# A change to a kernel

A Trainium2 kernel in Tile. Each change is traced through the code before it is run; then its result is given, and at the end why.

## The inputs

The reference program's inputs, by name, type and shape:

~~~text
x: float32 [16, 128, 256]
ctx_512: float32 [16, 128, 128]
itok_BxS2xS_0_7: int32 [16, 128, 128]
L0_attn_Wq: float32 [256, 256]
L0_attn_bq: float32 [256]
L0_attn_Wk: float32 [256, 256]
L0_attn_bk: float32 [256]
L0_attn_Wv: float32 [256, 256]
L0_attn_bv: float32 [256]
L0_attn_Wo: float32 [256, 256]
L0_attn_bo: float32 [256]
L0_xattn_proj_in: float32 [8, 512, 256]
L0_xattn_proj_out: float32 [8, 256, 512]
L0_ffn_weight: float32 [256, 256]
~~~

## The kernel

This version passes the check below.

~~~python
import math
from contextlib import ExitStack
import concourse.bass as bass
import concourse.tile as tile
from concourse import mybir
from concourse.bass import ts
from concourse.masks import make_identity
from concourse._compat import with_exitstack
F32 = mybir.dt.float32
BF16 = mybir.dt.bfloat16
I32 = mybir.dt.int32
AF = mybir.ActivationFunctionType
ALU = mybir.AluOpType
AX = mybir.AxisListType
P = 128
MASKED = -1e30
TAKEN = -3e38
MAGIC = 12582912.0
def view(ap, offset, dims):
    return bass.AP(ap.tensor, ap.offset + offset, [ap.ap[0], *dims])
@with_exitstack
def decoder_kernel(ctx: ExitStack, tc: tile.TileContext, i: dict, out: bass.AP):
    nc = tc.nc
    NB, S, D = 16, 128, 256
    NH, DH, TOPK = 16, 16, 32
    E, DFF = 8, 512
    SIZES = (1, 1, 2, 2, 2, 2, 2, 2, 2)
    SUBS = (1, 2, 2, 2, 2, 2, 2, 2, 2)
    HALF = S // 2
    FIRST = [sum(SIZES[:t]) for t in range(len(SIZES))]
    NT = len(SIZES)
    TB = max(SIZES)
    T = TB * S
    DC = D // P
    FIRST_UNITS = DC * SUBS[0]
    FC = DFF // P
    HC = NH // DC
    HG = HC // 2
    NQ = S // 32
    SCALE = 1.0 / (DH ** 0.5)
    const = ctx.enter_context(tc.tile_pool(name="const", bufs=1))
    wts = ctx.enter_context(tc.tile_pool(name="wts", bufs=1))
    b1 = ctx.enter_context(tc.tile_pool(name="b1", bufs=1))
    b2 = ctx.enter_context(tc.tile_pool(name="b2", bufs=2))
    b3 = ctx.enter_context(tc.tile_pool(name="b3", bufs=3))
    PS = bass.MemoryType.PSUM
    ps = ctx.enter_context(tc.tile_pool(name="ps", bufs=4, space=PS))
    psh = ctx.enter_context(tc.tile_pool(name="psh", bufs=2, space=PS))
    pso = ctx.enter_context(tc.tile_pool(name="pso", bufs=2, space=PS))
    ctx.enter_context(tc.manual_schedule(engines={e.engine for e in (nc.tensor, nc.vector, nc.scalar, nc.gpsimd)}))
    def psum(name, dtype=F32):
        return ps.tile([P, 512], dtype, tag="ps", name=name)
    def early(t, name, pool):
        if t > 3:
            return psum(name)
        if pool is psh:
            return pool.tile([P, 2, T], F32, tag="ph", name=name).rearrange("p w s -> p (w s)")
        return pool.tile([P, 512], F32, tag="po", name=name)
    def tokens(t):
        return slice(FIRST[t] * S, (FIRST[t] + SIZES[t]) * S)
    def load_T(t, q):
        xT = b3.tile([P, DC, T], F32, tag="xT", name=f"xT{t}")
        q.dma_start(xT[:, :, : SIZES[t] * S], i["xT"][:, tokens(t)].rearrange("(c p) s -> p c s", p=P))
        return xT
    def load_half(xT, t):
        src = i["xT"][:, : 2 * S].rearrange("(c p) (b h s) -> h c p b s", p=P, b=2, h=2)
        for c in range(DC):
            nc.sync.dma_start(view(xT[:, c], t * HALF, [[S, 2], [1, HALF]]), src[t, c])
    def load_x(t):
        x = b3.tile([P, TB, D], F32, tag="x", name=f"x{t}")
        if t < 2:
            for b in range(2):
                nc.sync.dma_start(x[ts(b, HALF), 0], i["x"][b * S + t * HALF : b * S + (t + 1) * HALF, :])
        else:
            nc.sync.dma_start(x[:, : SIZES[t]], i["x"][tokens(t), :].rearrange("(b p) d -> p b d", p=P))
        return x
    def load(t, q):
        return load_T(t, q), load_x(t)
    def load_gates(t):
        n, bs = SIZES[t], slice(FIRST[t], FIRST[t] + SIZES[t])
        w = b3.tile([P, TB, S], F32, tag="ctx", name=f"ctx{t}")
        k = b3.tile([P, TB, S], I32, tag="tok", name=f"tok{t}")
        for a, name in ((w, "ctx_512"), (k, "itok")):
            if t < 2:
                nc.sync.dma_start(
                    a[:, 0].rearrange("k (b s) -> k b s", b=2), i[name][:2, :, ts(t, HALF)].rearrange("b k s -> k b s")
                )
            else:
                nc.sync.dma_start(a[:, :n], i[name][bs].rearrange("b k s -> k b s"))
        return w, k
    def weight(name, loads):
        w = wts.tile([P, DC, D], F32, tag=name, name=name)
        src = i[name].rearrange("(c p) o -> p c o", p=P)
        for q, cols in loads:
            q.dma_start(w[:, :, cols], src[:, :, cols])
        return w
    wqT = weight("WqT", [(nc.scalar, ts(0, P))])
    xT0 = b3.tile([P, DC, T], F32, tag="xT", name="xT0")
    load_half(xT0, 0)
    wkT = weight("WkT", [(nc.sync, ts(0, P))])
    bq = const.tile([P, DC], F32, name="bq")
    bk = const.tile([P, DC], F32, name="bk")
    nc.scalar.dma_start(bq, i["bq"])
    nc.scalar.dma_start(bk, i["bk"])
    nc.scalar.preload_act_table_set("natural_log_exp_and_others")
    for w, name in ((wqT, "WqT"), (wkT, "WkT")):
        nc.sync.dma_start(w[:, :, ts(1, P)], i[name].rearrange("(c p) o -> p c o", p=P)[:, :, ts(1, P)])
    load_half(xT0, 1)
    loaded = xT0, load_x(0)
    wvT = weight("WvT", [(nc.sync, slice(0, D))])
    next_loaded = xT0, load_x(1)
    bo = const.tile([P, D], F32, name="bo")
    nc.sync.dma_start(bo, i["bo"].partition_broadcast(P))
    third_loaded = load(2, nc.sync)
    bv = const.tile([P, DC], F32, name="bv")
    with nc.allow_non_contiguous_dma(reason="one row"):
        nc.sync.dma_start(bv, i["bv"].rearrange("(c p) -> p c", p=P))
    woT = weight("WoT", [(nc.sync, slice(0, D))])
    wf = wts.tile([P, DC, D], F32, tag="Wf", name="Wf")
    nc.sync.dma_start(wf, i["Wf"].rearrange("(c p) o -> p c o", p=P))
    gates0 = load_gates(0)
    hada = wts.tile([P, P], F32, name="hada")
    w_in = wts.tile([P, E, DC, DFF], F32, name="w_in")
    w_out = wts.tile([P, E, FC, D], F32, name="w_out")
    def load_experts(es):
        for e in es:
            nc.sync.dma_start(w_in[:, e], i["w_in"][e].rearrange("(c p) d -> p c d", p=P))
            nc.sync.dma_start(w_out[:, e], i["w_out"][e].rearrange("(c p) d -> p c d", p=P))
    hm8 = const.tile([P, HC], F32, name="hm8")
    nc.gpsimd.memset(hm8, 1.0)
    for base, step in ((0, 1), (DH - 1, -1)):
        nc.gpsimd.affine_select(
            out=hm8, in_=hm8, compare_op=ALU.is_ge, fill=0.0, base=base, pattern=[[-DH * step, HC]],
            channel_multiplier=step,
        )
    hmask = const.tile([P, HG], F32, name="hmask")
    nc.gpsimd.tensor_tensor(hmask, hm8[:, :HG], hm8[:, HG:], ALU.add)
    cm4 = b2.tile([P, S], F32, tag="junk", name="cm4").rearrange("p (h k) -> p h k", h=HG)
    nc.gpsimd.memset(cm4, 0.0)
    nc.gpsimd.affine_select(
        out=cm4, in_=cm4, compare_op=ALU.is_ge, fill=MASKED, base=0, pattern=[[-32, HG], [-1, 32]], channel_multiplier=1
    )
    nc.gpsimd.affine_select(
        out=cm4, in_=cm4, compare_op=ALU.is_ge, fill=0.0, base=0, pattern=[[-32, HG], [0, 32]], channel_multiplier=1
    )
    cmask = const.tile([P, 32], F32, name="cmask")
    ident = const.tile([P, P], F32, name="ident")
    make_identity(nc, ident)
    ident16 = const.tile([P, P], BF16, name="ident16")
    nc.gpsimd.tensor_copy(ident16, ident)
    def buffers(shape, n, name):
        return [const.tile(shape, F32, name=f"{name}{k}") for k in range(n)]
    kTs = buffers([P, TB, 2, S], 5, "kT")
    pTs = buffers([P, HC, S], 2, "pT")
    vms = buffers([P, NH // 2, 3 * DH], 6, "vm")
    qblks = buffers([P, TB, NQ, HG, 32], 4, "qblk")
    def odd(vm):
        return vm[:, :, DH : 2 * DH]
    zero = const.tile([P, 1], F32, name="zero")
    nc.vector.memset(zero, 0.0)
    mask16 = b1.tile([P, TB, D], BF16, tag="qi", name="mask16").rearrange("p b d -> p (b d)")[:, : 3 * P]
    nc.vector.memset(mask16, 0.0)
    for z in (kTs[0][:, :, :, :HALF], kTs[1][:, :, :, :HALF]):
        nc.vector.memset(z, 0.0)
    nc.vector.tensor_reduce(cmask, cm4.rearrange("p h k -> p k h"), AX.X, ALU.add)
    for at, step in ((32, HALF), (2 * P, 32)):
        nc.gpsimd.tensor_copy(
            view(mask16, at, [[step, 4], [1, 32]]), cmask.unsqueeze(1).to_broadcast([P, 4, 32])
        )
    for z in (odd(vms[0]), odd(vms[1])):
        nc.vector.memset(z, 0.0)
    nc.vector.memset(pTs[0], 0.0)
    for z in (
        kTs[0][:, :, :, HALF:], qblks[0][:, 1], kTs[1][:, :, :, HALF:], qblks[1][:, 1],
        kTs[2], qblks[2], kTs[3], qblks[3], kTs[4],
    ):
        nc.gpsimd.memset(z, 0.0)
    def zeros_later(zs):
        for z in zs:
            nc.scalar.copy(z, zero.unsqueeze(2).to_broadcast(list(z.shape)))
    ROW = 640
    PLACE = {(0, 3): 0, (1, 3): 128, (0, 2): 256, (0, 0): 352, (1, 2): 384, (1, 0): 480, (0, 1): 512, (1, 1): 576}
    BLOCKS = [(0, 0), (1, 0), (0, 1), (1, 1), (0, 2), (1, 2), (0, 3), (1, 3)]
    WHOLE = [(PLACE[g, j], 32 * (j + 1)) for g, j in BLOCKS], 2, [(0, 352), (384, 256)], [(6, 2), (2, 2), (4, 2), (0, 2)]
    EARLY = [(2 * P + 32 * k, 32) for k in range(4)] + [(HALF * k, HALF) for k in range(4)], 4, [(0, 2 * P)], [(4, 4), (0, 4)]
    LATE = [(256, 96), (352, 96), (0, P), (P, P)], 0, [(0, 448)], [(2, 2), (0, 2)]
    NEWTON = 0.5 ** (1 / 3)
    eps = const.tile([P, 1], F32, name="eps")
    nc.vector.memset(eps, 1e-5)
    log_n = const.tile([P, 1], F32, name="log_n")
    nc.vector.memset(log_n, math.log(NEWTON))
    def root_begin(mv, n, name, eng):
        var = b2.tile([P, TB], F32, tag="var", name=f"var_{name}")[:, :n]
        eng.tensor_scalar(var, mv[:, :n, 1], 1e-5, None, ALU.add)
        rstd = b2.tile([P, TB], F32, tag="rstd", name=f"rstd_{name}")[:, :n]
        nc.scalar.activation(rstd, mv[:, :n, 1], AF.Ln, bias=eps)
        nc.scalar.activation(rstd, rstd, AF.Exp, scale=-0.5, bias=log_n)
        return var, rstd
    def root_end(var, rstd, n, eng):
        for b in range(n):
            r = rstd[:, b : b + 1]
            eng.tensor_scalar(var[:, b : b + 1], var[:, b : b + 1], r, r, ALU.mult, ALU.mult)
            eng.tensor_scalar(r, var[:, b : b + 1], 1.5 / NEWTON, r, ALU.subtract, ALU.mult)
    def norm(dst, src, name, eng=nc.gpsimd):
        n = src.shape[1]
        mv = b2.tile([P, TB, 2], F32, tag="mv", name=f"mv_{name}")
        for b in range(n):
            st = b2.tile([P, 6], F32, tag="st", name=f"st_{name}_{b}")
            nc.vector.bn_stats(st, src[:, b])
            nc.vector.bn_aggr(mv[:, b], st)
        var, rstd = root_begin(mv, n, name, eng)
        yield
        if name[0] == "e":
            yield
        root_end(var, rstd, n, eng)
        if eng is nc.gpsimd:
            yield
        for b in range(n):
            nc.vector.tensor_scalar(
                dst[:, b], src[:, b], mv[:, b, 0:1], rstd[:, b : b + 1], ALU.subtract, ALU.mult
            )
    def queries_keys(t, c, xT):
        n = SIZES[t]
        pps = [early(t, f"pqk{t}_{c}", psh).rearrange("p (w s) -> p w s", w=2)] * 2
        if (t, c) == (0, 0):
            pps = [pps[0], psum("pk").rearrange("p (w s) -> p w s", w=2)]
        for j, w in enumerate((wqT, wkT)):
            for cc in range(DC):
                nc.tensor.matmul(
                    pps[j][:, j, : n * S], w[:, cc, ts(c, P)],
                    view(xT[:, cc], t * HALF, [[S, 2], [1, HALF]]) if t < 2 else xT[:, cc], start=cc == 0, stop=cc == DC - 1
                )
        k = (max(t, 1) - 1) * DC + c
        kT, qblk = kTs[k % len(kTs)], qblks[k % len(qblks)]
        if t < 2:
            qblk = qblk.rearrange("p b m h q -> p (b m) h q")
        parts, n = (slice(t * HALF, (t + 1) * HALF), 2) if t < 2 else (slice(0, S), n)
        blocks = slice(NQ * t, NQ * (t + 1))
        m = 2 if t < 2 else NQ
        ins = None
        if (t, c) == (0, 0):
            for h in range(HG):
                nc.vector.tensor_scalar(
                    qblk[:, blocks, h], pps[0][:, 0, :S].rearrange("p (m q) -> p m q", q=32),
                    bq[:, c : c + 1], hmask[:, h : h + 1], ALU.add, ALU.mult,
                )
        else:
            qT = b2.tile([P, TB, S], F32, tag="qT", name=f"qT{t}_{c}").rearrange("p b s -> p (b s)")[:, : n * m * 32]
            ins = nc.scalar.activation(qT, pps[0][:, 0, : n * m * 32], AF.Identity, bias=bq[:, c : c + 1])
        for g in range(2):
            rows = ts(g, 64)
            ins = nc.scalar.activation(
                kT[rows, :n, g, parts], pps[1][rows, 1, : n * m * 32].rearrange("p (b s) -> p b s", b=n), AF.Identity,
                bias=bk[rows, c : c + 1],
            )
        if (t, c) == (0, 1):
            for h in range(HG):
                src = qT.rearrange("p (m q) -> p m q", q=32)
                if h % 2:
                    nc.scalar.activation(qblk[:, blocks, h], src, AF.Copy, scale=hmask[:, h : h + 1])
                else:
                    ins = nc.gpsimd.tensor_scalar(qblk[:, blocks, h], src, hmask[:, h : h + 1], None, ALU.mult)
        elif t == 1:
            for h in range(HC):
                ins = nc.sync.dma_start(
                    qblk[ts(h, DH), blocks, h % HG], qT[ts(h, DH)].rearrange("p (m q) -> p m q", q=32)
                )
        elif t > 1:
            for h in range(HC):
                ins = nc.sync.dma_start(
                    qblk[ts(h, DH), :n, :, h % HG].rearrange("p b m q -> p (b m) q"),
                    qT[ts(h, DH)].rearrange("p (b m q) -> p (b m) q", b=n, q=32),
                )
        return qblk, kT, ins
    def values(t, xT, x):
        for b in range(SIZES[t] if t else 2):
            pv = early(t, f"pv{t}_{b}", pso)
            for c in range(DC):
                nc.tensor.matmul(pv[:, :D], xT[:, c, ts(b, S)], wvT[:, c], start=c == 0, stop=c == DC - 1)
            ins = nc.scalar.copy(
                view(vms[(FIRST[t] + b) % len(vms)], 0, [[3 * DH, 8], [2 * DH, 2], [1, DH]]),
                pv[:, :D].rearrange("p (g h d) -> p g h d", g=8, h=2),
            )
    def residual(t):
        x = inputs[t][1]
        for b in range(SIZES[t]):
            nc.gpsimd.tensor_tensor(x[:, b], x[:, b], bo, ALU.add)
    def attn_scores(n, qblk, kT, b):
        t = units[n][0]
        def block(b, j):
            return (qblk[:, b, j] if t > 1 else qblk[:, NQ * t + 2 * b + j % 2]).rearrange("p h q -> p (h q)")
        if t == 0:
            part = psum(f"ps_{n}")
            nc.tensor.matmul(part[:, : 3 * P], ident16, mask16, start=True, stop=False)
            for b in range(2):
                for j, at, step in ((1, P * b, HALF), (0, 2 * P + HALF * b, 32)):
                    ins = nc.tensor.matmul(
                        view(part, at, [[step, 2], [1, 32 * (j + 1)]]), block(b, j),
                        kT[:, b, :, : 32 * (j + 1)], start=False, stop=b == 1 and j == 0,
                    )
            return part, ins
        sc = b2.tile([P, ROW], F32, tag="sc", name=f"sc{n}")
        if t == 1:
            part = psum(f"ps_{n}")
            for j, at, step in ((3, 0, P), (2, 256, 96)):
                ins = nc.tensor.matmul(
                    view(part, at, [[step, 2], [1, 32 * (j + 1)]]), block(b, j),
                    kT[:, b, :, : 32 * (j + 1)], start=True, stop=True,
                )
            nc.scalar.copy(sc[:, :448], part[:, :448])
            for at, step in ((96, P), (320, 96)):
                d = view(sc, at, [[step, 2], [1, 32]])
                nc.gpsimd.tensor_tensor(d, d, cmask.unsqueeze(1).to_broadcast([P, 2, 32]), ALU.add)
            return sc, ins
        parts = [psum(f"ps{k}_{n}") for k in range(2)]
        for j in (3, 2, 1, 0):
            at, step = PLACE[0, j] % 512, PLACE[1, j] - PLACE[0, j]
            ins = nc.tensor.matmul(
                view(parts[PLACE[0, j] // 512], at, [[step, 2], [1, 32 * (j + 1)]]),
                block(b, j), kT[:, b, :, : 32 * (j + 1)], start=True, stop=True,
            )
        for k, cols in enumerate((slice(0, 512), slice(512, ROW))):
            nc.scalar.copy(sc[:, cols], parts[k][:, : cols.stop - cols.start])
        for at, step, count, width in ((320, 128, 2, 2), (96, 128, 2, 1), (544, 64, 2, 1)):
            d = view(sc, at, [[step, count], [32, width], [1, 32]] if width > 1 else [[step, count], [1, 32]])
            m = cmask.unsqueeze(1).to_broadcast([P, count * width, 32])
            if width > 1:
                m = cmask.unsqueeze(1).unsqueeze(1).to_broadcast([P, count, width, 32])
            nc.gpsimd.tensor_tensor(d, d, m, ALU.add)
        return sc, ins
    weights, mids = {}, {}
    def attn_weights(n, sc):
        wk = b3.tile([P, ROW], F32, tag="wk", name=f"wk{n}")
        ex = b2.tile([P, ROW], F32, tag="ex", name=f"ex{n}")
        weights[n] = wk
        blocks, short, _, _ = kind = (EARLY, LATE, WHOLE)[min(units[n][0], 2)]
        count, half = len(blocks), len(blocks) // 2
        def keys(m):
            return slice(blocks[m][0], sum(blocks[m]))
        if kind is WHOLE:
            nc.gpsimd.memset(wk[:, keys(1)], 0.0)
        m8 = b2.tile([P, len(BLOCKS), TOPK], F32, tag="m8", name=f"m8{n}")[:, :count]
        nb = b2.tile([P, len(BLOCKS)], F32, tag="nb", name=f"nb{n}")[:, :count]
        z = b2.tile([P, len(BLOCKS)], F32, tag="z", name=f"z{n}")[:, :count]
        d8 = b2.tile([P, len(BLOCKS) - 2, TOPK], F32, tag="d8", name=f"d8{n}")[:, : count - short]
        def exponentials(ms):
            for m in ms:
                nc.scalar.activation(
                    ex[:, keys(m)], sc[:, keys(m)], AF.Exp, bias=nb[:, m : m + 1], scale=SCALE,
                    accum_out=z[:, m : m + 1] if m < short else None,
                )
        late = n == FIRST_UNITS
        for r in range(TOPK // 8):
            left = wk if r else sc
            for m in range(0 if r == 0 else short, count):
                nc.vector.max(m8[:, m, ts(r, 8)], left[:, keys(m)])
            if r == 0:
                nc.vector.tensor_scalar(nb, m8[:, :, 0], -SCALE, None, ALU.mult)
            if r == TOPK // 8 - 1:
                (nc.gpsimd if 3 < n <= LAST[2] else nc.vector).tensor_tensor(
                    d8, m8[:, short:], m8[:, short:, 0:1].to_broadcast([P, count - short, TOPK]), ALU.subtract
                )
                nc.scalar.activation(d8, d8, AF.Exp, scale=SCALE)
            yield
            if r == 1 + late:
                exponentials(range(half))
            if r == 2:
                exponentials(range(half, count))
            for m in range(short, count):
                nc.vector.match_replace(wk[:, keys(m)], m8[:, m, ts(r, 8)], left[:, keys(m)], TAKEN)
            yield
        unfinished[n] = wk, ex, z, d8, kind
        if n not in lag:
            attn_finish(n)
        yield
    unfinished = {}
    def attn_finish(n):
        wk, ex, z, d8, (blocks, short, spans, groups) = unfinished.pop(n)
        nc.vector.tensor_reduce(z[:, short:], d8, AX.X, ALU.add)
        rz = b2.tile([P, len(BLOCKS)], F32, tag="rz", name=f"rz{n}")[:, : len(blocks)]
        nc.vector.reciprocal(rz, z)
        for at, size in spans:
            cols = slice(at, at + size)
            nc.vector.scalar_tensor_tensor(wk[:, cols], wk[:, cols], TAKEN, ex[:, cols], ALU.is_equal, ALU.mult)
        for m, k in groups:
            (at, size), src = blocks[m], ex if m < short else wk
            dims = [[blocks[m + 1][0] - at, k], [1, size]]
            (nc.vector if n == 1 and m else nc.gpsimd).tensor_tensor(
                view(wk, at, dims), view(src, at, dims), rz[:, m : m + k].unsqueeze(2).to_broadcast([P, k, size]), ALU.mult
            )
    def attn_turn(n):
        p = weights.pop(n)
        big = psum(f"pta{n}")
        mid = mids[n] = psum(f"ptb{n}")
        t = units[n][0]
        pT = pTs[n % len(pTs)]
        if t == 0:
            for k in range(3):
                nc.tensor.transpose(big[:, ts(k, P)], p[:, ts(k, P)], ident)
            for g in range(2):
                nc.scalar.copy(
                    view(pT[:HALF, HG * g], 32, [[HALF, 2], [S, HG], [1, 32]]),
                    big[ts(g, HALF), : 2 * P].rearrange("p (b h q) -> p b h q", b=2, q=32),
                )
                for b in range(2):
                    nc.scalar.copy(
                        pT[:32, ts(g, HG), b * HALF : b * HALF + 32],
                        big[ts(2 * b + g, 32), 2 * P : 3 * P].rearrange("p (h q) -> p h q", q=32),
                    )
            return
        if t == 1:
            for k, (at, size) in enumerate(LATE[0]):
                nc.tensor.transpose(big[:size, ts(k, P)], p[:, at : at + size], ident)
            for rows, cols, q in ((96, slice(0, 256), HALF), (P, slice(256, 512), 96)):
                nc.scalar.copy(pT[:rows, :, q : q + 32], big[:rows, cols].rearrange("p (h q) -> p h q", q=32))
            return
        for k, at in enumerate((256, 384, 0, 128)):
            nc.tensor.transpose(big[:, ts(k, P)], p[:, at : at + P], ident)
        nc.tensor.transpose(mid[:, :P], p[:, 512 : 512 + P], ident)
        for rows, src, heads, q in (
            (96, big[0:96, 0:256], slice(0, 8), 64),
            (32, big[96:128, 0:256], slice(0, 8), 0),
            (128, big[:, 256:512], slice(0, 8), 96),
            (64, mid[0:64, :P], slice(0, 4), 32),
            (64, mid[64:128, :P], slice(4, 8), 32),
        ):
            nc.scalar.copy(pT[0:rows, heads, q : q + 32], src.rearrange("p (h q) -> p h q", q=32))
    def attn_apply(n, oT, c, b):
        pT, t = pTs[n % len(pTs)], units[n][0]
        av = mids.pop(n)[:, P : P + S]
        if t == 0:
            parts = [(k, ts(k, HALF), k * HALF) for k in range(2)]
        else:
            parts = [(b, slice(HALF, S), b * HALF) if t == 1 else (FIRST[t] + b, slice(0, S), b * S)]
        for k_b, (batch, qs, _) in enumerate(parts):
            vm = vms[batch % len(vms)]
            size = S if t > 1 else HALF
            for k in range(2):
                for g in range(4):
                    h = 2 * g + k
                    nc.tensor.matmul(
                        av[ts(g, 32), k_b * size : (k_b + 1) * size],
                        vm[:, c * HC // 2 + g, k * DH : (k + 2) * DH], pT[:, h, qs], start=k == 0, stop=k == 1,
                    )
        size = sum(S if t > 1 else HALF for _ in parts)
        to = parts[0][2]
        nc.scalar.activation(oT[:, c, to : to + size], av[:, :size], AF.Identity, bias=bv[:, c : c + 1])
    def attn_end(t, oT, x):
        n = SIZES[t]
        r = b1.tile([P, TB, D], F32, tag="r", name=f"r1_{t}")
        py = psum(f"py{t}").rearrange("p (b d) -> p b d", b=TB)
        for b in range(n):
            for c in range(DC):
                nc.tensor.matmul(py[:, b], oT[:, c, ts(b, S)], woT[:, c], start=c == 0, stop=c == DC - 1)
        yield
        nc.vector.scalar_tensor_tensor(r[:, :n], py[:, :n], -1.0, x[:, :n], ALU.mult, ALU.subtract)
        x1 = b2.tile([P, TB, D], F32, tag="x1", name=f"x1_{t}")
        yield from norm(x1[:, :n], r[:, :n], f"a{t}", nc.vector)
        yield
        todo.append((t, x1, transposed(t, x1)))
    def transposed(t, x1):
        n = SIZES[t]
        x1T = b2.tile([P, DC, T], F32, tag="x1T", name=f"x1T{t}")
        pt = psum(f"px1{t}").rearrange("p (c s) -> p c s", c=DC)
        for b in range(n):
            for c in range(DC):
                nc.tensor.transpose(pt[:, c, ts(b, S)], x1[:, b, ts(c, P)], ident)
        nc.scalar.copy(x1T[:, :, : n * S], pt[:, :, : n * S])
        return x1T
    gates = {}
    gating, summed = {}, {}
    def token_gates(t):
        summed[t] = -1
        n, (w, tok) = SIZES[t], gate_inputs.pop(t)
        wt = b1.tile([P, 2, TB, S], F32, tag="wt", name=f"wt{t}")
        tf = wt[:, 1]
        nc.gpsimd.tensor_copy(tf[:, :n], tok[:, :n])
        yield
        pg = psum(f"pg{t}").rearrange("p (a b s) -> p a b s", a=2, b=TB)
        for b in range(n):
            nc.tensor.transpose(pg[:, 0, b], w[:, b], ident)
            nc.tensor.transpose(pg[:, 1, b], tf[:, b], ident)
        nc.scalar.copy(wt[:, :, :n], pg[:, :, :n])
        gates[t] = gate = b2.tile([P, TB, E], F32, tag="gate", name=f"gate{t}")
        yield
        for e in range(E):
            for b in range(n):
                junk = b2.tile([P, S], F32, tag="junk", name=f"junk{t}_{b}_{e}")
                nc.vector.scalar_tensor_tensor(
                    junk, wt[:, 1, b], float(e), wt[:, 0, b], ALU.is_equal, ALU.mult,
                    accum_out=gate[:, b, e : e + 1],
                )
            summed[t] = e
            yield
    def experts(t, x1, x1T, acc):
        n = SIZES[t]
        up_cost, down_cost = 0.2 + 0.8 * n, 1.8
        def down(e, hT, bs=range(n)):
            while summed[t] < e:
                next(gating[t])
            part = None
            if t < NT - 1:
                part = b2.tile([P, TB, D], F32, tag="part", name=f"part{t}_{e}")
            for b in bs:
                po = pso.tile([P, 512], F32, tag="po", name=f"po{t}_{e}_{b}")[:, :D]
                for f in range(FC):
                    nc.tensor.matmul(
                        po, hT[:, f, ts(b, S)], w_out[:, e, f], start=f == 0, stop=f == FC - 1
                    )
                if t == NT - 1:
                    nc.vector.scalar_tensor_tensor(
                        acc[:, b], po, gates[t][:, b, e : e + 1], (acc if e else x1)[:, b], ALU.mult, ALU.add
                    )
                else:
                    nc.scalar.activation(part[:, b], po, AF.Copy, scale=gates[t][:, b, e : e + 1])
                yield down_cost
            if t < NT - 1:
                sums.append(lambda: nc.gpsimd.tensor_tensor(
                    acc[:, :n], (acc if e else x1)[:, :n], part[:, :n], ALU.add
                ))
        waiting, sums, ends, tiles = None, [], [], {}
        if t == NT - 1:
            hada_n = b2.tile([P, P], F32, tag="junk", name="hada_n")
            nc.sync.dma_start(hada_n, i["hada"][P:, P:])
        def last_steps(order):
            for k in order:
                next(ends[k], None)
        for e in range(E):
            hT = b2.tile([P, FC, T], F32, tag="hT", name=f"hT{t}_{e}")
            for k in range(FC // 2):
                ph = psh.tile([P, 2, T], F32, tag="ph", name=f"ph{t}_{e}_{k}")
                for f in range(2):
                    for c in range(DC):
                        nc.tensor.matmul(
                            ph[:, f, : n * S], w_in[:, e, c, ts(2 * k + f, P)], x1T[:, c, : n * S],
                            start=c == 0, stop=c == DC - 1,
                        )
                ins = nc.scalar.activation(hT[:, ts(k, 2), : n * S], ph[:, :, : n * S], AF.Relu)
                if k == 1 and sums:
                    sums.pop(0)()
                yield up_cost
            if t == NT - 1 and e == E - 1:
                for b in range(n):
                    for k, one in enumerate((waiting, (e, hT))):
                        yield from down(*one, [b])
                        last_steps([0] * b)
                    ends.append(last_ffn(t, b, acc, tiles, hada_n))
                    last_steps([b])
                last_steps((0, 1, 0, 1, 0, 1, 1, 0, 1, 1, 0, 1) if n == 2 else [0] * 7)
                return
            if waiting:
                yield from down(*waiting)
            waiting = (e, hT)
        yield from down(*waiting)
        for add in sums:
            add()
    def cost(n):
        return E * (2 * (0.2 + 0.8 * n) + 1.8 * n)
    wfT = wts.tile([P, DC, D], BF16, name="wfT")
    wfs = wts.tile([P, D], F32, name="wfs")
    def ternary():
        for c in range(DC):
            s = b2.tile([P, 1], F32, tag="ws", name=f"ws{c}")
            up = b1.tile([P, D], F32, tag="t1", name=f"wup{c}")
            nc.scalar.activation(up, wf[:, c], AF.Abs, accum_out=s)
            nc.gpsimd.tensor_scalar(s, s, 1.0 / D, 1e-5, ALU.mult, ALU.max)
            half = b2.tile([P, 2], F32, tag="wrs", name=f"wrs{c}")
            for k, f in enumerate((0.5, -0.5)):
                nc.gpsimd.tensor_scalar(half[:, k : k + 1], s, f, None, ALU.mult)
            nc.gpsimd.tensor_scalar(up, wf[:, c], half[:, 0:1], None, ALU.is_gt)
            lo = b1.tile([P, D], F32, tag="t2", name=f"wlo{c}")
            nc.gpsimd.tensor_scalar(lo, wf[:, c], half[:, 1:2], None, ALU.is_lt)
            tern = b2.tile([P, D], BF16, tag="tern", name=f"tern{c}")
            nc.gpsimd.tensor_tensor(tern, up, lo, ALU.subtract)
            yield
            yield
            pt = psum(f"pwf{c}", BF16)
            for k in range(DC):
                nc.tensor.transpose(pt[:, ts(k, P)], tern[:, ts(k, P)], ident16)
            nc.scalar.copy(wfT[:, :, ts(c, P)], pt[:, :D].rearrange("p (c s) -> p c s", c=DC))
            pw = psum(f"pws{c}")
            nc.tensor.matmul(pw[:, :P], s.to_broadcast([P, P]), ident, start=True, stop=True)
            nc.scalar.copy(wfs[:, ts(c, P)], pw[:, :P])
        yield
    FFN_STEPS = 19
    def tmp(name, tag, dtype=F32):
        return b1.tile([P, TB, D], dtype, tag=tag, name=name)
    def product(y, pf, s, x2, n, eng):
        for b in range(n):
            nc.vector.scalar_tensor_tensor(y[:, b], pf[:, b], s[:, b : b + 1], wfs, ALU.mult, ALU.mult)
        eng.tensor_tensor(x2, y, x2, ALU.add)
    def pairs(a, c, half):
        n = a.shape[1]
        return view(a, c * half, [[2 * half, n * D // (2 * half)], [1, half]])
    def ffn(t, acc):
        n = 2 if t == 1 else SIZES[t]
        x2 = tmp(f"x2_{t}", "x2")[:, :n]
        yield from norm(x2, acc[:, :n], f"e{t}", nc.vector if t < 3 else nc.gpsimd)
        yield
        xh = x2
        for k in range(8):
            from_, xh, half = xh, tmp(f"xh{t}_{k}", ("t1", "xh")[k % 2])[:, :n], P >> k
            for c, op in enumerate((ALU.add, ALU.subtract)):
                nc.gpsimd.tensor_tensor(pairs(xh, c, half), pairs(from_, 0, half), pairs(from_, 1, half), op)
            yield
        s = b2.tile([P, TB], F32, tag="qs", name=f"qs{t}")[:, :n]
        nc.vector.tensor_reduce(s, xh, AX.X, ALU.max, apply_absolute_value=True)
        nc.vector.tensor_scalar(s, s, 16 * 1e-5, 1.0 / 7.0, ALU.max, ALU.mult)
        rs = b2.tile([P, TB], F32, tag="qrs", name=f"qrs{t}")[:, :n]
        nc.vector.reciprocal(rs, s)
        nc.gpsimd.tensor_scalar(s, s, 1.0 / 16.0, None, ALU.mult)
        q = tmp(f"q{t}", "t1")[:, :n]
        for b in range(n):
            nc.vector.tensor_scalar(q[:, b], xh[:, b], rs[:, b : b + 1], MAGIC, ALU.mult, ALU.add)
        qi = tmp(f"qi{t}", "qi", BF16)[:, :n]
        nc.vector.tensor_scalar(qi, q, MAGIC, 7.0, ALU.subtract, ALU.min)
        yield
        pq = psum(f"pq{t}", BF16).rearrange("p (b d) -> p b d", b=TB)
        for b in range(n):
            for c in range(DC):
                nc.tensor.transpose(pq[:, b, ts(c, P)], qi[:, b, ts(c, P)], ident16)
        qT = tmp(f"qiT{t}", "qiT", BF16)[:, :n]
        nc.scalar.copy(qT, pq[:, :n])
        yield
        pf = psum(f"pf{t}").rearrange("p (b d) -> p b d", b=TB)
        for b in range(n):
            for c in range(DC):
                nc.tensor.matmul(pf[:, b], qT[:, b, ts(c, P)], wfT[:, c], start=c == 0, stop=c == DC - 1)
        yield
        y = tmp(f"y{t}", "t2")[:, :n]
        product(y, pf, s, x2, n, nc.gpsimd)
        yield
        yield from norm(y, x2, f"f{t}")
        if t == 1:
            for b in range(2):
                nc.sync.dma_start(out[ts(b, S), :].rearrange("(h p) d -> p h d", h=2), y[ts(b, HALF)])
        else:
            nc.sync.dma_start(out[tokens(t), :].rearrange("(b p) d -> p b d", p=P), y)
        yield
    def last_ffn(t, b, acc, tiles, hada_n):
        tag = f"{t}_{b}"
        def part(name, tag, dtype=F32):
            if name not in tiles:
                tiles[name] = tmp(f"{name}{t}", tag, dtype)
            return tiles[name][:, b]
        def norm_begin(src, name):
            mv = b2.tile([P, TB, 2], F32, tag="mv", name=f"mv_{name}{tag}")
            st = b2.tile([P, 6], F32, tag="st", name=f"st_{name}{tag}")
            nc.vector.bn_stats(st, src)
            nc.vector.bn_aggr(mv[:, 0], st)
            return mv[:, 0], root_begin(mv, 1, f"{name}{tag}", nc.vector)
        mv, (var, w) = norm_begin(acc[:, b], "e")
        xm = part("xm", "t1")
        nc.vector.tensor_scalar(xm, acc[:, b], mv[:, 0:1], None, ALU.subtract)
        yield
        pt = psum(f"psd{tag}")
        for c in range(DC):
            nc.tensor.transpose(pt[:, ts(c, P)], xm[:, ts(c, P)], ident)
        xmT = part("xmT", "xh")
        nc.scalar.copy(xmT, pt[:, :D])
        root_end(var, w, 1, nc.vector)
        least = b2.tile([P, 1], F32, tag="least", name=f"least{tag}")
        nc.gpsimd.tensor_scalar(least, mv[:, 1:2], 1e-5, w, ALU.add, ALU.mult)
        nc.gpsimd.tensor_scalar(least, least, -1e-5 / 7.0, None, ALU.mult)
        x2 = part("x2", "x2")
        nc.gpsimd.tensor_scalar(x2, xm, w, None, ALU.mult)
        yield
        px = psum(f"pxh{tag}")
        for k in range(DC):
            for c in range(DC):
                nc.tensor.matmul(
                    px[:, ts(k, P)], xmT[:, ts(c, P)], hada_n if k * c else hada, start=c == 0, stop=c == DC - 1
                )
        yield
        s = b2.tile([P, TB], F32, tag="qs", name=f"qs{tag}")[:, :1]
        nc.vector.tensor_reduce(s, px[:, :D], AX.X, ALU.max, apply_absolute_value=True)
        nc.vector.tensor_scalar(s, s, 1.0 / 7.0, least, ALU.mult, ALU.max)
        rs = b2.tile([P, TB], F32, tag="qrs", name=f"qrs{tag}")[:, :1]
        nc.vector.reciprocal(rs, s)
        q = part("q", "t2")
        nc.vector.tensor_scalar(q, px[:, :D], rs, MAGIC, ALU.mult, ALU.add)
        qi = part("qi", "qi", BF16)
        nc.vector.tensor_scalar(qi, q, MAGIC, 7.0, ALU.subtract, ALU.min)
        nc.gpsimd.tensor_tensor(s, s, w, ALU.mult)
        yield
        pq = psum(f"pq{tag}", BF16)
        for c in range(DC):
            nc.tensor.transpose(pq[:, ts(c, P)], qi[:, ts(c, P)], ident16)
        qT = part("qiT", "qiT", BF16)
        nc.scalar.copy(qT, pq[:, :D])
        yield
        pf = psum(f"pf{tag}")
        for c in range(DC):
            nc.tensor.matmul(pf[:, :D], qT[:, ts(c, P)], wfT[:, c], start=c == 0, stop=c == DC - 1)
        yield
        y = part("y", "r")
        nc.vector.scalar_tensor_tensor(y, pf[:, :D], s, wfs, ALU.mult, ALU.mult)
        nc.vector.tensor_tensor(x2, y, x2, ALU.add)
        mv, (var, w) = norm_begin(x2, "f")
        yield
        root_end(var, w, 1, nc.vector)
        nc.vector.tensor_scalar(y, x2, mv[:, 0:1], w, ALU.subtract, ALU.mult)
        toks = slice((FIRST[t] + b) * S, (FIRST[t] + b + 1) * S)
        nc.sync.dma_start(out[toks, :], y)
        yield
    units = [(t, c, b) for t in range(NT) for c in range(DC) for b in range(SUBS[t])]
    inputs, qk, outs, scores = {0: loaded, 1: next_loaded, 2: third_loaded}, {}, {}, {}
    gate_inputs = {0: gates0}
    todo = []
    projected = []
    def project(u):
        if u >= len(units) or units[u][:2] in projected:
            return
        t, c, _ = units[u]
        projected.append((t, c))
        *qk[t, c], ins = queries_keys(t, c, inputs[t][0])
        if c == 0 and 2 < t < NT - 1:
            inputs[t + 1] = load(t + 1, nc.sync)
        if t == 2:
            with tc.issue_after(ins.ins):
                load_experts(range(3) if c == 0 else range(3, E))
                if c:
                    nc.sync.dma_start(hada, i["hada"][0:P, 0:P])
        if (t, c) == (1, DC - 1):
            gate_inputs[1] = load_gates(1)
    def carry(t):
        if t < NT:
            values(t, *inputs[t])
            for k in (0, 1) if t == 0 else (t,):
                residual(k)
    def score(u):
        if u < len(units):
            t, c, b = units[u]
            scores[u], ins = attn_scores(u, *qk[t, c], b)
            return ins
    STEPS = 2 * (TOPK // 8) + 1
    LAG = 1
    LAST = [DC * sum(SUBS[: t + 1]) - 1 for t in range(NT)]
    plan = {}
    lag = {u: LAG for u in range(len(units)) if u > FIRST_UNITS and u not in LAST}
    def at(step, fn, *args):
        plan.setdefault(step, []).append(lambda: fn(*args))
    def open_tile(t):
        outs[t] = b2.tile([P, DC, T], F32, tag="oT", name=f"oT{t}")
    def products(u):
        t, c, b = units[u]
        attn_apply(u, outs[t], c, b)
    ending = {}
    def end(t):
        if t not in ending:
            ending[t] = attn_end(t, outs[t], inputs[t][1])
        next(ending[t], None)
    def next_of_gates(t):
        if t not in gating:
            gating[t] = token_gates(t)
        next(gating[t], None)
    def next_gates(t):
        if t < NT:
            gate_inputs[t] = load_gates(t)
    for u, (t, c, b) in enumerate(units):
        s, quick = STEPS * (u + 1), u < FIRST_UNITS
        if (c, b) == (0, 0):
            at(s - STEPS, open_tile, t)
        if u in lag:
            at(s + lag[u], attn_finish, u)
        late = lag.get(u, 0)
        turn = s + (0 if quick else late + 2 if u in lag else 1)
        at(turn, attn_turn, u)
        at(turn + 2, products, u)
        if u == LAST[t]:
            for k in (2, 3, 4, 4) if quick else (4, 6, 8, 9):
                at(s + k, end, t)
            for k in (-3, -1, *range(5, 5 + E)) if quick else (-5, -3, *range(9, 9 + E)):
                at(s + k, next_of_gates, t)
            at(s - 1, next_gates, t + 2)
    for u in range(len(units) - 1):
        at(STEPS * u + (5 if u == FIRST_UNITS else 1), score, u + 1)
    for step, u in ((3, 2), (5, 4), (7, 6), (STEPS + 3, 8)):
        at(step, project, u)
    for step, t in ((7, 2),):
        at(step, carry, t)
    for u in range(FIRST_UNITS + 1, len(units)):
        at(STEPS * u + 5, project, u + 6)
        if u + 6 < len(units) and units[u + 6][1:] == (0, 0):
            at(STEPS * u + 7, carry, units[u + 6][0])
    for step, zs in ((1, [odd(vms[2]), odd(vms[3])]), (6, [pTs[1], odd(vms[4]), odd(vms[5])])):
        at(step, zeros_later, zs)
    weights_of_last = ternary()
    for step in (38, 40, 47, 49, 56):
        at(step, next, weights_of_last)
    begin = [STEPS * (LAST[t] + 1) + (10 if t else 5) for t in range(NT)]
    def attention():
        project(0)
        score(0)
        project(1)
        carry(0)
        inputs[3] = load(3, nc.sync)
        for u in range(len(units)):
            yield from attn_weights(u, scores.pop(u))
        for _ in range(begin[-1] - STEPS * len(units)):
            yield
    def rest():
        ready = None
        for t in range(NT):
            while not todo:
                yield None
            _, x1, x1T = todo.pop(0)
            if t != 1:
                both = b2.tile([P, TB, D], F32, tag="acc", name=f"acc{t}")
            acc = both[:, t : t + 1] if t < 2 else both
            slots, taken, first = E * (2 + SIZES[t]), 0, 5 if t < 4 else 3
            for k, c in enumerate(experts(t, x1, x1T, acc)):
                if ready and (k - first) * FFN_STEPS >= taken * (slots - 1 - first):
                    taken += 1
                    next(ready, None)
                yield c
            for _ in ready or ():
                pass
            ready = ffn(t, both) if 0 < t < NT - 1 else None
    def pace(step):
        got = 0.0
        for t in range(NT - 1):
            part = min(max(step - begin[t], 0), begin[t + 1] - begin[t])
            got += cost(SIZES[t]) * part / (begin[t + 1] - begin[t])
        return got
    work = rest()
    done = 0.0
    for step, _ in enumerate(attention()):
        for fn in plan.get(step, ()):
            fn()
        while done < pace(step):
            c = next(work)
            if c is None:
                break
            done += c
    for _ in work:
        pass
def kernel(**inputs):
    import numpy as np
    import concourse.bacc as bacc
    from concourse.bass_utils import run_bass_kernel_spmd
    a = {k: np.asarray(v) for k, v in inputs.items()}
    D, P_ = 256, 128
    x = a["x"].reshape(-1, D)
    h = np.array([[1.0]])
    while h.shape[0] < D:
        h = np.block([[h, h], [h, -h]])
    laid = {
        "x": x,
        "xT": x.T,
        "ctx_512": a["ctx_512"],
        "itok": a["itok_BxS2xS_0_7"],
        "WqT": a["L0_attn_Wq"].T,
        "WkT": a["L0_attn_Wk"].T,
        "WvT": a["L0_attn_Wv"].T,
        "WoT": a["L0_attn_Wo"].T,
        "bq": a["L0_attn_bq"].reshape(2, P_).T,
        "bk": a["L0_attn_bk"].reshape(2, P_).T,
        "bv": a["L0_attn_bv"],
        "bo": a["L0_attn_bo"],
        "w_in": a["L0_xattn_proj_in"].transpose(0, 2, 1),
        "w_out": a["L0_xattn_proj_out"].transpose(0, 2, 1),
        "Wf": a["L0_ffn_weight"],
        "hada": (h / np.sqrt(D)).astype(np.float32),
    }
    nc = bacc.Bacc("TRN2", target_bir_lowering=False, num_devices=1)
    arrays, args = {}, {}
    for name, v in laid.items():
        v = np.ascontiguousarray(v)
        arrays[f"in_{name}"] = v
        args[name] = nc.dram_tensor(f"in_{name}", v.shape, mybir.dt.from_np(v.dtype), kind="ExternalInput").ap()
    out = nc.dram_tensor("out_y", x.shape, F32, kind="ExternalOutput").ap()
    with tile.TileContext(nc) as tc:
        decoder_kernel(tc, args, out)
    r = run_bass_kernel_spmd(nc, [arrays], core_ids=[0])
    return r.results[0]["out_y"].reshape(a["x"].shape)
~~~

## The check

Each version is built for the chip and then run in the instruction-level simulator with its race detector on. The run must end, and the outputs must be finite and agree with the reference within bounds. A version can fail by a data race, a semaphore race, a deadlock, NaN or inf, wrong values, a read of memory that it has not written, or a refusal by the build. The simulator fills memory that was never written with NaN and refuses most reads of bytes that still belong to an earlier tile. Tile gives a tile its slot at its first write; tiles of one tag take their slots in the order in which the code first writes them, while other ready work may be reordered; a deadlock over slots is found when the kernel is built. The race detector takes semaphore waits and drains, with what follows from them, as order. Queue order serves between TensorE's matmuls and transposes, except in the row-tile case below; on another engine it does not order a compute instruction's write after an earlier compute instruction's read, whatever the distance. It also counts as data races, when nothing orders them, two engines on one PSUM bank and 32-partition quadrant, reads included; two matmuls from different row tiles of one tiling mode into one bank and quadrant; and two Pool instructions in which different Q7 cores both read or both write the same 16 partitions, the cores being counted from each operand's start partition. A wait on an engine's compute instruction covers its earlier compute instructions. Most reads of SBUF or PSUM bytes last written under another tensor's name are refused, padding included.

## Change 1, to the kernel above

~~~diff
--- before.py
+++ after.py
@@ -253,10 +253,10 @@
                 kT[rows, :n, g, parts], pps[1][rows, 1, : n * m * 32].rearrange("p (b s) -> p b s", b=n), AF.Identity,
                 bias=bk[rows, c : c + 1],
             )
-        if (t, c) == (0, 1):
+        if (t, c) in ((0, 1), (1, 0)):
             for h in range(HG):
                 src = qT.rearrange("p (m q) -> p m q", q=32)
-                if h % 2:
+                if h % 2 and t == 0:
                     nc.scalar.activation(qblk[:, blocks, h], src, AF.Copy, scale=hmask[:, h : h + 1])
                 else:
                     ins = nc.gpsimd.tensor_scalar(qblk[:, blocks, h], src, hmask[:, h : h + 1], None, ALU.mult)
@@ -357,7 +357,7 @@
             if r == 0:
                 nc.vector.tensor_scalar(nb, m8[:, :, 0], -SCALE, None, ALU.mult)
             if r == TOPK // 8 - 1:
-                (nc.gpsimd if 3 < n <= LAST[2] else nc.vector).tensor_tensor(
+                nc.vector.tensor_tensor(
                     d8, m8[:, short:], m8[:, short:, 0:1].to_broadcast([P, count - short, TOPK]), ALU.subtract
                 )
                 nc.scalar.activation(d8, d8, AF.Exp, scale=SCALE)
@@ -716,10 +716,10 @@
         *qk[t, c], ins = queries_keys(t, c, inputs[t][0])
         if c == 0 and 2 < t < NT - 1:
             inputs[t + 1] = load(t + 1, nc.sync)
-        if t == 2:
+        if (t, c) in ((1, 1), (2, 0)):
             with tc.issue_after(ins.ins):
-                load_experts(range(3) if c == 0 else range(3, E))
-                if c:
+                load_experts(range(3) if t == 1 else range(3, E))
+                if t == 2:
                     nc.sync.dma_start(hada, i["hada"][0:P, 0:P])
         if (t, c) == (1, DC - 1):
             gate_inputs[1] = load_gates(1)
@@ -737,7 +737,7 @@
     LAG = 1
     LAST = [DC * sum(SUBS[: t + 1]) - 1 for t in range(NT)]
     plan = {}
-    lag = {u: LAG for u in range(len(units)) if u > FIRST_UNITS and u not in LAST}
+    lag = {u: LAG for u in range(len(units)) if u not in (LAST[0], *LAST[1:])}
     def at(step, fn, *args):
         plan.setdefault(step, []).append(lambda: fn(*args))
     def open_tile(t):
@@ -775,9 +775,9 @@
             at(s - 1, next_gates, t + 2)
     for u in range(len(units) - 1):
         at(STEPS * u + (5 if u == FIRST_UNITS else 1), score, u + 1)
-    for step, u in ((3, 2), (5, 4), (7, 6), (STEPS + 3, 8)):
+    for step, u in ((3, 2), (STEPS + 3, 4), (2 * STEPS + 3, 6), (3 * STEPS + 3, 8)):
         at(step, project, u)
-    for step, t in ((7, 2),):
+    for step, t in ((2 * STEPS + 5, 2),):
         at(step, carry, t)
     for u in range(FIRST_UNITS + 1, len(units)):
         at(STEPS * u + 5, project, u + 6)
@@ -786,7 +786,7 @@
     for step, zs in ((1, [odd(vms[2]), odd(vms[3])]), (6, [pTs[1], odd(vms[4]), odd(vms[5])])):
         at(step, zeros_later, zs)
     weights_of_last = ternary()
-    for step in (38, 40, 47, 49, 56):
+    for step in (60, 62, 69, 71, 78):
         at(step, next, weights_of_last)
     begin = [STEPS * (LAST[t] + 1) + (10 if t else 5) for t in range(NT)]
     def attention():
~~~

### Trace

1. Hunks in order.
 - `queries_keys`: unit pair (1,0) fills `qblk` with gpsimd multiplies by `hmask` instead of sync DMAs; `h % 2 and t == 0` keeps the scalar path for tile 0.
 - `attn_weights`: the `d8` subtract always runs on VectorE.
 - `project`: expert loads move from (2,0),(2,1) to (1,1),(2,0); `hada` moves to (2,0).
 - `lag`: now every unit that is not in `LAST`.
 - `project` steps become 3, 12, 21, 30; `carry(2)` moves from step 7 to 23.
 - `ternary` steps become 60, 62, 69, 71, 78.

2. Constants by hand. `SUBS = (1, 2, 2, ...)` and DC = 2 give units 0,1 for tile 0, units 2 to 5 for tile 1, 6 to 9 for tile 2, 10 to 13 for tile 3. FIRST_UNITS = 2, STEPS = 2*4+1 = 9, LAST = 1, 5, 9, 13, and so on. Unit u owns steps 9u to 9u+8.

3. `queries_keys` for (1,0). `blocks = slice(4, 8)` of the flattened eight blocks of `qblks[0]`; `qT` has n*m*32 = 2*2*32 = 128 columns, so `src` is [P, 4, 32], the shape of `qblk[:, 4:8, h]`. All operands are SBUF and `hmask` is a [P,1] scalar, legal on GpSimd. Is every row written? The multiply writes all 128 rows for h = 0..3, zeros included. The earlier `nc.gpsimd.memset` of `qblks[0][:, 1]` is merely overwritten, and Tile tracks that overlap. `ins` ends as the h = 3 instruction and is not used for (1,0). This place is closed.

4. `d8` on VectorE: SBUF operands, one broadcast from `m8`, itself written by `nc.vector.max`. Tile supplies the waits, including the one before the scalar Exp. Nothing is lost.

5. `load_experts` after (1,1): for t == 1, c == 1 the branch `elif t == 1` assigns `ins = nc.sync.dma_start(...)`, so `issue_after` hangs the loads on a sync instruction as the old tile 2 branch did. For (2,0), `elif t > 1` does the same. Experts 0..2 are requested at step 12, the rest at 21; `begin[0]` = 9*2+5 = 23. Every expert load is thus emitted before any reader. Closed by program order plus Tile's dependencies.

6. Projection steps against scores. `score(u+1)` runs at 9u+1, except 23 for u = 2. Score 2 at step 10 uses (1,0) from step 3. Score 3 at 23 likewise. Score 4 at 28 uses (1,1) from step 12. Score 6 at 46 uses (2,0) from step 21. Score 8 at 64 uses (2,1) from step 30. The loop from u = 3 asks `project(9)` at step 32, already projected, and returns; `project(10)` is at 41. No missing key in `qk`.

7. `carry(2)` at 23 writes `vms[2]`, `vms[3]`, zeroed in their odd part at step 1; first reader is products of unit 6, after step 63. `x2` gains `bo` before `attn_end(2)`. Good.

8. `ternary`: `wfT` and `wfs` finish by step 78; the first `ffn` (t = 1) becomes `ready` after experts of tile 1 and is stepped during tile 2, `begin[2]` = 90+10 = 100. Written in time.

9. Now `lag`. The comprehension excludes 1, 5, 9, ...; the old condition `u > FIRST_UNITS` is gone, so units 0 and 2 are added. Unit 2: `attn_finish` at 27+1 = 28, turn at 27+1+2 = 30. Finish precedes turn, and the LATE kind has short = 0. Harmless.

10. Unit 0: does finish still precede turn? In `attn_weights(0)`, `if n not in lag: attn_finish(n)` now skips, as 0 is in `lag`. The plan holds `at(s + lag[u], attn_finish, u)` with s = 9: step 10. The turn is `turn = s + (0 if quick else late + 2 if u in lag else 1)`; `quick` is 0 < 2, true, so turn = 9 + 0 = 9. The conditional parses as 0 for quick whatever `lag` says. So `attn_turn(0)` is emitted at step 9 and `attn_finish(0)` at step 10: the order is reversed.

11. What does `attn_turn(0)` read? `p = weights.pop(0)` is `wk0`, set at the start of `attn_weights`. It runs `nc.tensor.transpose(big[:, ts(k, P)], p[:, ts(k, P)], ident)` for k = 0, 1, 2, that is columns 0 to 383. Who has written them? EARLY has blocks 0..3 at 256 + 32k, width 32, and blocks 4..7 at 64k, width 64, with short = 4. `match_replace` runs for m in `range(short, count)`, so only columns 0..255. `memset` of `wk` happens only for `kind is WHOLE`. The exponentials write `ex`, not `wk`. Columns 256..383 get their first write from the group (0, 4) in `attn_finish`, `view(wk, at, dims)` with at = 256.

12. Could Tile's dependency tracking reverse this? It orders by traced accesses: at the transpose there is no earlier writer of columns 256..383, so no wait exists; the later writes become WAR against the transpose. They are also held back behind it. On every schedule the transpose k = 2 reads bytes not yet written. `wk0` is the first tile of its tag in `b3`, so its slot had no earlier owner and holds the NaN fill.

13. Consequences. The k = 0 and 1 transposes read raw scores with TAKEN marks in place of weights, which alone would be wrong values. The k = 2 read hands NaN to `big`, then to `pT[:32, ...]`, and through `attn_apply(0)` to `oT` and tile 0 and 1 outputs. The root and first event is the read of unwritten columns.

14. Other candidates: unit 1 stays in LAST, is finished inside `attn_weights`, and turns at 18; fine. No slot cycle is visible: `wk0` is released after the step 10 finish, and `wk3` is first written during unit 3.

15. Weighing: the unit 0 finish at step 10 after the turn at step 9 is certain on every schedule. It should be met first as a read of never-written columns of `wk0`; if only the resulting values were inspected it would show as NaN. The remaining hunks look sound. Forecast: failure by unwritten read, with NaN as the less likely label.

Verdict before the run: it reads memory that it has not written, or goes out of bounds (chance of passing: 3 in 100).

### Result

The version produced NaN or inf.

~~~text
NonfiniteError: pta0_326 has 4096 nan elements, 100%
~~~

## Trying a fix

Steps 10 and 11 found it: `pta0_326` is `big` of unit 0, and 4096 elements are one copied 32 by 128 block of columns `2 * P : 3 * P`. `turn` must follow `attn_finish(0)`; moving it keeps unit 0 in `lag`, as the change intended.

~~~diff
--- before.py
+++ after.py
@@ -765,5 +765,5 @@
             at(s + lag[u], attn_finish, u)
         late = lag.get(u, 0)
-        turn = s + (0 if quick else late + 2 if u in lag else 1)
+        turn = s + (late if quick else late + 2 if u in lag else 1)
         at(turn, attn_turn, u)
         at(turn + 2, products, u)
~~~

Unit 0 now turns at step 10, where its finish is already first in the plan's list, and its products move to step 12. Unit 1 has `late` 0 and still turns at 18. The new risk is PSUM: `ps_1`, `pta0`, `ps_2` and `ptb0` share four slots, but `pta0` and `ps_2` are copied out promptly, so no slot cycle is expected. A later fault hidden by the first remains possible. Chance of passing: 88 in 100.

The patched version passed the check.

The pass is the simulator's; the patched version was not run on a chip. The patch cures the fault: at step 10 the plan lists `attn_finish(0)` before `attn_turn(0)`, so Tile makes the transposes wait for the writes. Unit 0 stays in `lag`; its transposes and products come one step later than in change 1, and no other unit's turn moves. The pass bears out the forecast that no slot cycle arises.

## Why change 1 failed

The deciding rule is issue order: Tile's dependencies follow traced accesses, so a reader traced before the writer gets no wait for it. The same turn line stands in the passing kernel, where `u > FIRST_UNITS` kept unit 0 out of `lag`, so it finished inside `attn_weights`. A chip would be harmed too: it would transpose stale bytes in one block and unnormalised scores in the others (not run).

The trace in hindsight. Steps 10 and 11 decided it, and both hold.

Step 13 is false in "tile 0 and 1 outputs": `attn_apply(0)` writes `outs[0]`, tile 0's `oT`; unit 2 overwrites the `pT` columns 64 to 95 that it reads, so the printed code carries no NaN to tile 1. Step 15 is false in "NaN as the less likely label": the run reports NaN, and did not stop at the read of `wk0`.

No second fault was named, and the patched version settles the doubts closed in steps 3 to 9 for the simulator, with the hunks tested together.

To carry over. When a change defers a step that writes, recompute for each affected unit the step of its reader, reading any nested conditional as Python parses it, and check that the writer is issued first.
